# A change to a kernel

A Trainium2 kernel in raw Bass. Each change is traced through the code before it is run; then its result is given, and at the end why.

## The inputs

From the reference program:

~~~python
kernel_name = 'mk_metaformer_d1_conv_nhwc512_r4_4f874f'
~~~

The reference program's inputs, by name, type and shape:

~~~text
x: float32 [8, 16, 16, 128]
L0_conv_w_qkv: float32 [128, 384]
L0_conv_q_gamma: float32 [16]
L0_conv_q_beta: float32 [16]
L0_conv_k_gamma: float32 [16]
L0_conv_k_beta: float32 [16]
L0_ffn_gate_w: float32 [8, 128]
L0_ffn_gate_b: float32 [8]
L0_ffn_w1: float32 [8, 128, 512]
L0_ffn_b1: float32 [8, 512]
L0_ffn_w2: float32 [8, 512, 128]
L0_ffn_b2: float32 [8, 128]
~~~

## The kernel

This version passes the check below. Parts that the changes do not touch are left out, as marked.

~~~python
from contextlib import ExitStack
import numpy as np
import concourse.bass as bass
from concourse import mybir
F32 = mybir.dt.float32
F16 = mybir.dt.float16
BF16 = mybir.dt.bfloat16
I32 = mybir.dt.int32
U16 = mybir.dt.uint16
U32 = mybir.dt.uint32
ALU = mybir.AluOpType
ACT = mybir.ActivationFunctionType
AX = mybir.AxisListType.X
P = 128
HEADS, DH = 8, 16
TOPK = 2
CAP_FACTOR = 1.2
LN_C_EPS, LN_H_EPS, LN_T_EPS = 1e-6, 1e-5, 1e-5
UPPER_DIGITS = (4, 4, 3, 3)
LOWER_DIGITS = (3, 3, 3, 3, 4)
def build(nc, x, w_qkv, q_gamma, q_beta, k_gamma, k_beta, gate_w, gate_b, w1, b1, w2, b2, out):
    B, L, W, C = x.shape
    N = L * W
    T = B * N
    E, _, HID = w1.shape
    NT = T // P
    TPB = N // P
    HC = HID // P
    CAP = int(CAP_FACTOR * T / E)
    CHUNKS = [(c * P, min(P, CAP - c * P)) for c in range(-(-CAP // P))]
    NC = len(CHUNKS)
    LAST, HALF = NC - 1, P // 2
    assert CHUNKS[LAST][1] <= HALF and E % 2 == 0
    TE = NT * E
    ROW = C + 2 * E
    SPILL = (2 + E) * T
    MAJ = 32
    SUB = P // MAJ
    CM = NC * SUB
    GROUPS = ((0, 2), (2, 4), (4, 8))
    PER_PAIR = 2 * NC + 1
    ROUNDS = [(half, sum(ds[i + 1:]), d) for half, ds in enumerate((UPPER_DIGITS, LOWER_DIGITS)) for i, d in enumerate(ds)]
    NR = len(ROUNDS)
    CAND = 2 ** max(d for _, _, d in ROUNDS) - 1
    FAR = 4096.0
    CUTS = (0, 3 * NT // 8, 3 * NT // 4, NT)
    GATHERS_AFTER = (10, 3, 4, 3)
    QUARTERS = [(q * NT // 4, (q + 1) * NT // 4) for q in range(4)]
    X_PARTS = [(0, 1), (1, 2), (2, B // 2), (B // 2, B)]
    def part_of(b):
        return next(n for n, (_, end) in enumerate(X_PARTS) if b < end)
# ... lines 52 to 55 left out
    table = nc.dram_tensor("table", [T, ROW], F32, kind="Internal").ap()
    table_d = table.rearrange("(t p) c -> p t c", p=P)
    parts = nc.dram_tensor("parts", [SPILL + (E // 2 + 1) * P, C], F32, kind="Internal").ap()
    parts_d = parts[0:2 * T, :].rearrange("(k t p) c -> p k t c", k=2, p=P)
    parts_flat = parts[0:2 * T, :].rearrange("(p t) c -> p (t c)", p=P)
    with ExitStack() as ctx:
        def sb(name, shape, dt=F32):
            return ctx.enter_context(nc.sbuf_tensor(name, shape, dt))
        def sem(name):
            return ctx.enter_context(nc.semaphore(name))
# ... lines 66 to 72 left out
        w1_sb = sb("w1_sb", [C, E, HID])
        w2_sb = sb("w2_sb", [P, E, HC, C])
        ident = sb("ident", [P, P])
# ... lines 76 to 93 left out
        own_block = sb("own_block", [P, P // MAJ])
# ... lines 95 to 97 left out
        spread = sb("spread", [P, SUB, P], F16)
# ... lines 99 to 136 left out
        b1T = sb("b1T", [P, E * HC])
# ... lines 138 to 173 left out
        oh_maj = sb("oh_maj", [P, E, MAJ, NT], F16)
        oh_cm = sb("oh_cm", [P, E, CM, NT], F16)
        oh_tok = sb("oh_tok", [P, E, CM, NT], F16)
        grid = [sb(f"grid{g}", [P, SUB, e1 - e0, NC], F16) for g, (e0, e1) in enumerate(GROUPS)]
        index = sb("index", [P, E // 2 * PER_PAIR], U32)
        PAIR_ROWS = 2 * LAST + 1
# ... lines 180 to 182 left out
        xgT = sb("xgT", [C, 2, CAP])
        hid = sb("hid", [P, 2, HC, CAP])
        wb2 = sb("wb2", [P, 2, NC, C])
        y = q_work[:, :, :].rearrange("p a t -> p (a t)")[:, 0:E * LAST * C].rearrange(
            "p (e n c) -> p e n c", e=E, n=LAST)
        xg_rows = xg.bitcast(U32)
        TAILS = E // 2 + 1
# ... lines 190 to 192 left out
        banks = [ctx.enter_context(nc.psum_tensor(f"bank{i}", [P, 512], F32)) for i in range(8)]
        ps_T, ps_q, ps_kv, ps_d, ps_o, ps_T1, ps_qss, misc = banks
        ps_logit = misc[:, 0:TE]
        ps_small = misc[:, 256:512]
        ps_run = banks[1][:, 0:2 * TE]
        ps_h = [banks[1], banks[2], banks[3], banks[4]]
        ps_x = banks[0]
        ps_ys = [banks[5], banks[7]]
        ps_grids = [banks[6], banks[4], banks[7]]
        ps_indexes = [banks[3], banks[5], banks[6]]
        ps_tails = [banks[0], banks[0], banks[4]]
        ps_cnt = banks[7]
        x_in = [sem(f"x_in{n}") for n in range(len(X_PARTS))]
        wqkv_in, vecs_in, gate_in, b_in, w1_in, w2_in = (sem(n) for n in (
            "wqkv_in", "vecs_in", "gate_in", "b_in", "w1_in", "w2_in"))
        pool_step, dve_step = sem("pool_step"), sem("dve_step")
        ident_ready, const_ready, warm_ready = sem("ident_ready"), sem("const_ready"), sem("warm_ready")
        wh_ready, wv_ready, wmean_done, wc_ready, vec_ready, gatec_ready = (
            sem("wh_ready"), sem("wv_ready"), sem("wmean_done"), sem("wc_ready"), sem("vec_ready"), sem("gatec_ready"))
        rows_ready = sem("rows_ready")
        cols_T, cols_ready, eps_ready = sem("cols_T"), sem("cols_ready"), sem("eps_ready")
        gate_T, b1T_done = sem("gate_T"), sem("b1T_done")
        var_ready, std_ready, rstd_ready = sem("var_ready"), sem("std_ready"), sem("rstd_ready")
        T_done, T_copied = sem("T_done"), sem("T_copied")
        q_done, q_copied, kv_done, kv_copied = sem("q_done"), sem("q_copied"), sem("kv_done"), sem("kv_copied")
        qss_done, kqvar_ready, kqstd_ready, kqrstd_ready, kn_ready = (
            sem("qss_done"), sem("kqvar_ready"), sem("kqstd_ready"), sem("kqrstd_ready"), sem("kn_ready"))
        d_done, dots_ready, o_done, o_used, x1_ready = (
            sem("d_done"), sem("dots_ready"), sem("o_done"), sem("o_used"), sem("x1_ready"))
        var2_ready, std2_ready, shift2_ready, x2_ready = (
            sem("var2_ready"), sem("std2_ready"), sem("shift2_ready"), sem("x2_ready"))
        T1_done, T1_copied, logit_done = sem("T1_done"), sem("T1_copied"), sem("logit_done")
        shifted_ready, exp_ready, routed_ready = sem("shifted_ready"), sem("exp_ready"), sem("routed_ready")
        compared, summed, member_ready, run_done = (
            sem("compared"), sem("summed"), sem("member_ready"), sem("run_done"))
        onehot_ready, grid_done, grid_ready, index_done, index_ready = (
            sem("onehot_ready"), sem("grid_done"), sem("grid_ready"), sem("index_done"), sem("index_ready"))
        pair_gathered = [sem(f"pair_gathered{g}") for g in range(E // 2)]
        gathered = [sem(f"gathered{e}") for e in range(E)]
        xgT_done, xgT_ready, h_done, h_ready, y_done, y_ready = (
            sem("xgT_done"), sem("xgT_ready"), sem("h_done"), sem("h_ready"), sem("y_done"), sem("y_ready"))
        table_out, cleared, chosen = sem("table_out"), sem("cleared"), sem("chosen")
        pool_started = sem("pool_started")
        zeros_ready, put_early, put_last = sem("zeros_ready"), sem("put_early"), sem("put_last")
        first_in = [sem(f"first_in{q}") for q in range(4)]
        second_in = [sem(f"second_in{q}") for q in range(4)]
        summed_out, out_done = sem("summed_out"), sem("out_done")
        block = ctx.enter_context(nc.Block())
        def img(b):
            return slice(b * TPB, (b + 1) * TPB)
        def cols(b):
            return slice(b * N, (b + 1) * N)
        def xg_chunk(e, c):
            if c < LAST:
                return xg[:, e // 2, e % 2 * LAST + c, :]
            at = e % 2 * HALF
            return xg[at:at + CHUNKS[LAST][1], e // 2, 2 * LAST, :]
        EARLY_PUTS = LAST * (E - 1) + E // 2
        def tail_of(e):
            return (E // 2, 0) if e == E - 1 else (e // 2, e % 2 * HALF)
        def group_of(e):
            return next((e0, e1) for e0, e1 in GROUPS if e0 <= e < e1)
        def index_at(e, c):
            e0, _ = group_of(e)
            return e0 // 2 * PER_PAIR + (e - e0) * NC + c
        def tail_index_at(e):
            e0, e1 = group_of(e)
            return e0 // 2 * PER_PAIR + (e1 - e0) * NC + (e - e0) // 2
        STEPS = B + 5
        def live(b):
            return 0 <= b < B
        @block.sync
        def _(sp):
            for n, (b0, b1_) in enumerate(X_PARTS):
                part = slice(b0 * TPB, b1_ * TPB)
                sp.dma_start(x_sb[:, part, :], x_d[:, part, :]).then_inc(x_in[n], 16)
                if n == 0:
                    sp.dma_start(wqkv[:, :], w_qkv).then_inc(wqkv_in, 16)
                if n == 1:
                    for k, v in enumerate((q_gamma, q_beta, k_gamma, k_beta)):
                        sp.dma_start(vecs[:, k, :], v.partition_broadcast(P)).then_inc(vecs_in, 16)
                    sp.dma_start(gate_rows[:, :], gate_w).then_inc(gate_in, 16)
            sp.dma_start(gate_bias[:, :], gate_b.partition_broadcast(P)).then_inc(gate_in, 16)
            sp.dma_start(b1_rows[:, :], b1.rearrange("e (c p) -> (e c) p", p=P)).then_inc(b_in, 16)
            sp.dma_start(w1_sb[:, :, :], w1.rearrange("e c h -> c e h")).then_inc(w1_in, 16)
            sp.dma_start(w2_sb[:, :, :, :].rearrange("p e c d -> p (e c) d"),
                         w2.rearrange("e (c p) d -> p (e c) d", p=P)).then_inc(w2_in, 16)
            sp.dma_start(b2_sb[:, :, :].rearrange("p e c -> p (e c)"),
                         b2.rearrange("e c -> (e c)").partition_broadcast(P)).then_inc(b_in, 16)
            sp.wait_ge(zeros_ready, 1)
            for n in range(4):
                sp.dma_start(parts_flat[:, n * 8 * C:(n + 1) * 8 * C], zeros[:, :]).then_inc(cleared, 16)
            sp.wait_ge(x2_ready, NT)
            sp.wait_ge(routed_ready, 2)
            sp.dma_start(table_d, rows[:, :, :]).then_inc(table_out, 16)
            sp.wait_ge(table_out, 16)
            sp.wait_ge(cleared, 64)
            sp.wait_ge(put_early, 16 * EARLY_PUTS)
            for q, (t0, t1) in enumerate(QUARTERS):
                sp.dma_start(first_part[:, t0:t1, :], parts_d[:, 0, t0:t1, :]).then_inc(first_in[q], 16)
            sp.wait_ge(put_last, 16 * NC)
            for q, (t0, t1) in enumerate(QUARTERS):
                sp.dma_start(second_part[:, t0:t1, :], parts_d[:, 1, t0:t1, :]).then_inc(second_in[q], 16)
            for q, (t0, t1) in enumerate(QUARTERS):
                sp.wait_ge(summed_out, q + 1)
                sp.dma_start(out_d[:, t0:t1, :], x1[:, t0:t1, :]).then_inc(out_done, 16)
            sp.wait_ge(out_done, 64)
        @block.gpsimd
        def _(pool):
            steps = [0]
            def link(ins):
                steps[0] += 1
                ins.then_inc(pool_step, 1)
                pool.wait_ge(pool_step, steps[0])
# ... lines 307 to 351 left out
            def scale_k(b):
                def by_head(a):
                    return a.rearrange("p t (h d) -> p t h d", d=DH)
                pool.wait_ge(kv_copied, 4 * b + 2)
                pool.wait_ge(kqrstd_ready, b + 1)
                link(pool.tensor_tensor(by_head(kn[:, img(b), :]), by_head(kv[:, img(b), 0:C]),
                                        kq_rstd[:, img(b), 0, :].unsqueeze(3).broadcast_to([P, TPB, HEADS, DH]), ALU.mult))
                pool.tensor_tensor(by_head(kn[:, img(b), :]), by_head(kn[:, img(b), :]),
                                   vecs[:, 2, :].unsqueeze(1).unsqueeze(1).broadcast_to([P, TPB, HEADS, DH]),
                                   ALU.mult).then_inc(kn_ready, 1)
            def residual(b):
                pool.wait_ge(o_used, b + 1)
                pool.tensor_tensor(x1[:, img(b), :], att[:, img(b), :], xb[:, img(b), :], ALU.add).then_inc(x1_ready, 1)
            pool.memset(zeros[:, :], 0.0).then_inc(zeros_ready, 1)
            pool.memset(y_tail[:, :, :], 0.0)
            pool.iota(tail_rows[:, :], [[P, TAILS]], base=SPILL, channel_multiplier=1)
            pool.iota(third_up[:, :], [[T, E]], base=3 * T, channel_multiplier=0, allow_small_or_imprecise_dtypes=True)
            pool.iota(spill_id[:, :, :], [[P, NT], [T, E]], base=2 * T, channel_multiplier=1,
                      allow_small_or_imprecise_dtypes=True)
            pool.wait_ge(vecs_in, 64)
            pool.tensor_copy(kbeta_rows[:, :, :],
                             vecs[:, 3, :].unsqueeze(1).broadcast_to([P, HEADS, DH])).then_inc(vec_ready, 1)
            for s in range(STEPS):
                if live(s - 3):
# ... lines 376 to 378 left out
            late_constants()
            def gather(e, c):
                pool.wait_ge(index_ready, 2 * GROUPS.index(group_of(e)) + (1 if c < LAST else 2))
                if c < LAST:
                    pool.indirect_dma_start(
                        out=xg_chunk(e, c), out_offset=None, in_=table,
                        in_offset=bass.IndirectOffsetOnAxis(ap=index[:, index_at(e, c):index_at(e, c) + 1], axis=0)).then_inc(gathered[e], 16)
                else:
                    pool.indirect_dma_start(
                        out=xg[:, e // 2, 2 * LAST, :], out_offset=None, in_=table,
                        in_offset=bass.IndirectOffsetOnAxis(ap=index[:, tail_index_at(e):tail_index_at(e) + 1], axis=0)
                    ).then_inc(pair_gathered[e // 2], 16)
            pool.wait_ge(chosen, 1)
            pool.tensor_copy(rows[:, :, C:C + E], g3[:, :, :]).then_inc(routed_ready, 1)
            link(pool.tensor_scalar(choice[:, :, :], choice[:, :, :], float(T), None, ALU.mult))
            link(pool.tensor_tensor(choice[:, :, :], choice[:, :, :],
                                    third_up[:, :].unsqueeze(1).broadcast_to([P, NT, E]), ALU.subtract))
            link(pool.tensor_tensor(choice[:, :, :], choice[:, :, :], g4[:, :, :], ALU.mult))
            link(pool.tensor_tensor(choice[:, :, :], choice[:, :, :], spill_id[:, :, :], ALU.add))
            pool.tensor_copy(rows_index, choice[:, :, :]).then_inc(routed_ready, 1)
            def put(e):
# ... lines 400 to 402 left out
                for c in range(LAST):
                    at = e % 2 * LAST + c
                    pool.wait_ge(y_ready, NC * e + c + 1)
                    pool.indirect_dma_start(
                        out=parts, out_offset=bass.IndirectOffsetOnAxis(
                            ap=xg_rows[:, e // 2, at, C + E + e:C + E + e + 1], axis=0),
                        in_=y[:, e, c, :], in_offset=None).then_inc(done, 16)
                if e % 2 == 1 or e == E - 2:
                    tail, _ = tail_of(e)
                    n = HALF if e >= E - 2 else P
                    pool.wait_ge(y_ready, NC * (e + 1))
                    pool.indirect_dma_start(
                        out=parts, out_offset=bass.IndirectOffsetOnAxis(ap=tail_rows[0:n, tail:tail + 1], axis=0),
                        in_=y_tail[0:n, tail, :], in_offset=None).then_inc(done, 16)
            pool.wait_ge(table_out, 16)
            pool.indirect_dma_start(out=first_gather, out_offset=None, in_=table,
# ... lines 419 to 434 left out
        def _(act):
            def copy_xT(b):
                act.wait_ge(T_done, b + 1)
                act.activation(xT[:, cols(b)], ps_T[:, 0:N], ACT.Copy).then_inc(T_copied, 1)
            def token_std(b):
                act.wait_ge(var_ready, b + 1)
                act.activation(std[:, img(b)], mv[:, img(b), 1], ACT.Sqrt, bias=eps[:, 0:1]).then_inc(std_ready, 1)
            act.wait_ge(eps_ready, 1)
            act.activation(sqrt_first[:, :], eps[:, 0:1], ACT.Sqrt)
            act.wait_ge(wqkv_in, 16)
            act.activation(w_h[:, 2 * C:3 * C], wqkv[:, 2 * C:3 * C], ACT.Copy).then_inc(wv_ready, 1)
            copy_xT(0)
            token_std(0)
            act.wait_ge(vecs_in, 64)
            act.activation(q_rows[:, :, :, :], vecs[0:1, 0:2, :].unsqueeze(2).broadcast_to([1, 2, HEADS, DH]),
                           ACT.Copy).then_inc(rows_ready, 1)
            act.wait_ge(cols_T, 1)
            act.activation(q_cols[:, :], ps_small[:, 0:2], ACT.Copy).then_inc(cols_ready, 1)
            act.wait_ge(cols_ready, 1)
            for s in range(STEPS):
# ... lines 455 to 458 left out
                if live(s):
                    act.wait_ge(q_done, s + 1)
                    act.activation(qsqT[:, cols(s)], ps_q[:, 0:N], ACT.Square).then_inc(q_copied, 1)
                    act.activation(qT[:, cols(s)], ps_q[:, 0:N], ACT.Copy, scale=q_cols[:, 0:1]).then_inc(q_copied, 1)
                if live(s - 1):
                    act.wait_ge(kqvar_ready, s)
                    act.activation(kq_std[:, img(s - 1), :, :], kq_var[:, img(s - 1), :, :], ACT.Sqrt,
                                   bias=zero1[:, :]).then_inc(kqstd_ready, 1)
                if live(s):
                    src = ps_kv[:, :].rearrange("p (t c) -> p t c", t=TPB)
                    act.wait_ge(kv_done, s + 1)
                    act.activation(ksq[:, img(s), :], src[:, :, 0:C], ACT.Square).then_inc(kv_copied, 1)
                    act.activation(kv[:, img(s), 0:C], src[:, :, 0:C], ACT.Copy).then_inc(kv_copied, 1)
                    act.wait_ge(rstd_ready, s + 1)
                    for i in range(TPB):
                        t = s * TPB + i
                        act.activation(kv[:, t, C:2 * C], src[:, i, C:2 * C], ACT.Copy,
                                       scale=rstd[:, t:t + 1]).then_inc(kv_copied, 1)
                if live(s - 4):
                    act.wait_ge(T1_done, s - 3)
                    act.activation(x1T[:, cols(s - 4)], ps_T1[:, 0:N], ACT.Copy).then_inc(T1_copied, 1)
            act.wait_ge(var2_ready, 1)
            act.activation(std2[:, :], mv2[:, :, 1], ACT.Sqrt, bias=eps[:, 1:2]).then_inc(std2_ready, 1)
            act.wait_ge(shifted_ready, 1)
            act.activation(expd[:, :, :], shifted[:, :, :], ACT.Exp).then_inc(exp_ready, 1)
            act.wait_ge(shift2_ready, 1)
            for t in range(NT):
                act.activation(rows[:, t, 0:C], x1[:, t, :], ACT.Identity, bias=shift2[:, t:t + 1],
                               scale=rstd2[:, t:t + 1]).then_inc(x2_ready, 1)
            def tokens_in(e):
                act.wait_ge(xgT_done, e + 1)
                act.activation(xgT[:, e % 2, :], ps_x[:, 0:CAP], ACT.Copy).then_inc(xgT_ready, 1)
            act.activation(gelu_first[:, :], eps[:, 0:1], ACT.Gelu)
            tokens_in(0)
            for e in range(E):
                if e == 1:
                    tokens_in(1)
                for c in range(HC):
                    act.wait_ge(h_done, HC * e + c + 1)
                    if e >= 2 and c == 0:
                        act.wait_ge(y_done, NC * (e - 1))
                    act.activation(hid[:, e % 2, c, :], ps_h[c][:, 0:CAP], ACT.Gelu,
                                   bias=b1T[:, e * HC + c:e * HC + c + 1]).then_inc(h_ready, 1)
        @block.vector
        def _(dve):
            steps = [0]
            def link(ins):
                steps[0] += 1
                ins.then_inc(dve_step, 1)
                dve.wait_ge(dve_step, steps[0])
            def stats(b):
                dve.wait_ge(x_in[part_of(b)], 16)
                for t in range(b * TPB, (b + 1) * TPB):
                    ins = dve.bn_stats(stat[:, t, :], x_sb[:, t, :])
                link(ins)
                for t in range(b * TPB, (b + 1) * TPB):
                    ins = dve.bn_aggr(mv[:, t, :], stat[:, t, :])
                ins.then_inc(var_ready, 1)
            def stats_rest(b):
                dve.wait_ge(var_ready, b + 1)
                dve.tensor_scalar(eps_var[:, img(b)], mv[:, img(b), 1], LN_C_EPS, LN_H_EPS, ALU.add, ALU.mult)
                dve.wait_ge(std_ready, b + 1)
                dve.reciprocal(rstd[:, img(b)], std[:, img(b)]).then_inc(rstd_ready, 1)
# ... lines 522 to 590 left out
            def per_tile(s):
                return s[:, :].unsqueeze(2).broadcast_to([P, NT, E])
# ... lines 593 to 675 left out
            def onehot_tok(g, t0=0, t1=NT):
                e0, e1 = GROUPS[g]
                m, n = e1 - e0, t1 - t0
                link(dve.tensor_tensor(oh_cm[:, e0:e1, :, t0:t1],
                                       cm[:, e0:e1, t0:t1].unsqueeze(2).broadcast_to([P, m, CM, n]),
                                       iota_cm[:, :, t0:t1].unsqueeze(1).broadcast_to([P, m, CM, n]), ALU.is_equal))
                dve.tensor_tensor(oh_tok[:, e0:e1, :, t0:t1].rearrange("p e n t -> p (e n) t"),
                                  oh_cm[:, e0:e1, :, t0:t1].rearrange("p e n t -> p (e n) t"),
                                  token16[:, t0:t1].unsqueeze(1).broadcast_to([P, m * CM, n]), ALU.mult)
            def onehot_maj(g, t0=0, t1=NT):
                e0, e1 = GROUPS[g]
                m, n = e1 - e0, t1 - t0
                dve.tensor_tensor(oh_maj[:, e0:e1, :, t0:t1],
                                  maj[:, e0:e1, t0:t1].unsqueeze(2).broadcast_to([P, m, MAJ, n]),
                                  iota_maj[:, :, t0:t1].unsqueeze(1).broadcast_to([P, m, MAJ, n]),
                                  ALU.is_equal).then_inc(onehot_ready, 1)
            def copy_grid(g):
                e0, e1 = GROUPS[g]
                m = e1 - e0
                rows_of = slice(0, MAJ * m)
                dve.wait_ge(grid_done, g + 1)
                dve.tensor_tensor(grid[g][rows_of, :, :, :],
                                  ps_grids[g][rows_of, 0:CM * m].rearrange("p (e c b) -> p b e c", b=SUB, c=NC),
                                  own_block[rows_of, 0:m].unsqueeze(1).unsqueeze(3).broadcast_to([MAJ * m, SUB, m, NC]),
                                  ALU.mult).then_inc(grid_ready, 1)
            def copy_index(g):
                e0, e1 = GROUPS[g]
                at, n = e0 // 2 * PER_PAIR, (e1 - e0) // 2 * PER_PAIR
                m = e1 - e0
                dve.wait_ge(index_done, 2 * g + 1)
                dve.tensor_copy(index[:, at:at + m * NC], ps_indexes[g][:, 0:m * NC]).then_inc(index_ready, 1)
                dve.wait_ge(index_done, 2 * g + 2)
                dve.tensor_copy(index[:, at + m * NC:at + n], ps_tails[g][:, 0:m // 2]).then_inc(index_ready, 1)
            def tokens_in(e):
                dve.wait_ge(xgT_done, e + 1)
                if e >= 2:
                    dve.wait_ge(h_done, HC * (e - 1))
                dve.tensor_copy(xgT[:, e % 2, :], ps_x[:, 0:CAP]).then_inc(xgT_ready, 1)
            def weigh_bias(e):
                at, last = e % 2 * HALF, CHUNKS[LAST][1]
                tail = slice(at, at + last)
                mine = slice(e % 2 * LAST, (e % 2 + 1) * LAST)
                dve.wait_ge(xgT_done, e + 1)
                if e >= 2:
                    dve.wait_ge(y_ready, NC * (e - 1))
                slot_of, to = tail_of(e)
                dve.tensor_copy(tail_rows[to:to + last, slot_of:slot_of + 1],
                                xg_rows[tail, e // 2, 2 * LAST, C + E + e:C + E + e + 1])
                dve.tensor_tensor(wb2[:, e % 2, 0:LAST, :], b2_sb[:, e, :].unsqueeze(1).broadcast_to([P, LAST, C]),
                                  xg[:, e // 2, mine, C + e:C + e + 1].broadcast_to([P, LAST, C]), ALU.mult)
                link(dve.tensor_scalar(wb2[tail, e % 2, LAST, :], b2_sb[tail, e, :], xg[tail, e // 2, 2 * LAST, C + e:C + e + 1],
                                       None, ALU.mult))
            def tokens_out(e):
                for c, (_, n) in enumerate(CHUNKS):
                    at = e % 2 * HALF if c == LAST else 0
                    own = slice(at, at + n)
                    dve.wait_ge(y_done, NC * e + c + 1)
                    slot_of, to = tail_of(e)
                    target = y[:, e, c, :] if c < LAST else y_tail[to:to + n, slot_of, :]
                    dve.scalar_tensor_tensor(target, ps_ys[(NC * e + c) % 2][own, 0:C],
                                             xg_chunk(e, c)[:, C + e:C + e + 1], wb2[own, e % 2, c, :],
                                             ALU.mult, ALU.add).then_inc(y_ready, 1)
            onehot_tok(0, 0, NT // 2)
            onehot_maj(0, 0, NT // 2)
            onehot_tok(0, NT // 2, NT)
            onehot_maj(0, NT // 2, NT)
            onehot_tok(1)
            copy_grid(0)
            onehot_maj(1)
            copy_index(0)
            onehot_tok(2)
            copy_grid(1)
            onehot_maj(2)
            copy_index(1)
            copy_grid(2)
            copy_index(2)
            dve.wait_ge(b_in, 32)
            weigh_bias(0)
            tokens_out(0)
            weigh_bias(1)
            for e in range(1, E):
                if e + 1 < E:
                    tokens_in(e + 1)
                tokens_out(e)
                if e + 1 < E:
                    weigh_bias(e + 1)
            for q, (t0, t1) in enumerate(QUARTERS):
                dve.wait_ge(first_in[q], 16)
                ins = dve.tensor_tensor(x1[:, t0:t1, :], x1[:, t0:t1, :], first_part[:, t0:t1, :], ALU.add)
            link(ins)
            for q, (t0, t1) in enumerate(QUARTERS):
                dve.wait_ge(second_in[q], 16)
                dve.tensor_tensor(x1[:, t0:t1, :], x1[:, t0:t1, :], second_part[:, t0:t1, :],
                                  ALU.add).then_inc(summed_out, 1)
        @block.tensor
        def _(pe):
            def keep_warm(bank, times, width=512):
                for _ in range(times):
                    pe.matmul(bank[:, 0:width], warm_rhs[:, 0:P], warm_rhs[:, 0:width], start=True, stop=True)
            def transpose_x(b):
                pe.wait_ge(x_in[part_of(b)], 16)
                if b == 0:
                    pe.wait_ge(ident_ready, 1)
                else:
                    pe.wait_ge(T_copied, b)
                for i in range(TPB):
                    ins = pe.transpose(ps_T[:, i * P:(i + 1) * P], x_sb[:, b * TPB + i, :], ident[:, :])
                ins.then_inc(T_done, 1)
            def project(b):
# ... lines 785 to 787 left out
                else:
                    pe.wait_ge(q_copied, 2 * b)
                pe.matmul(ps_q[:, 0:N], w_c[:, 0:C], xT[:, cols(b)], start=True, stop=True).then_inc(q_done, 1)
                if b >= 1:
                    pe.wait_ge(kv_copied, 4 * b)
# ... lines 793 to 797 left out
            def sum_q(b):
                pe.wait_ge(q_copied, 2 * b + 1)
                if b == 0:
                    pe.wait_ge(const_ready, 1)
                else:
                    pe.wait_ge(kqvar_ready, b)
                for i in range(TPB):
                    t = b * TPB + i
                    ins = pe.matmul(ps_qss[:, i * HEADS:(i + 1) * HEADS], qsqT[:, t * P:(t + 1) * P],
                                    head_mask[:, ::DH], start=True, stop=True)
                ins.then_inc(qss_done, 1)
# ... lines 809 to 822 left out
            def attend(b):
                pe.wait_ge(q_copied, 2 * (b + 1))
                pe.wait_ge(dots_ready, b + 1)
                if b >= 1:
                    pe.wait_ge(o_used, b)
                for i in range(TPB):
                    t = b * TPB + i
                    pe.matmul(ps_o[:, i * P:(i + 1) * P], qT[:, t * P:(t + 1) * P], dots[:, b, :],
                              start=True, stop=True)
                pe.matmul(ps_o[:, TPB * P:TPB * P + P], q_cols[:, 1:2].broadcast_to([P, P]), dots[:, b, :],
                          start=True, stop=True).then_inc(o_done, 1)
            def transpose_x1(b):
                pe.wait_ge(x1_ready, b + 1)
                if b >= 1:
                    pe.wait_ge(T1_copied, b)
                for i in range(TPB):
                    ins = pe.transpose(ps_T1[:, i * P:(i + 1) * P], x1[:, b * TPB + i, :], ident[:, :])
                ins.then_inc(T1_done, 1)
            def gate(b):
                pe.wait_ge(T1_copied, b + 1)
                for i in range(TPB):
                    t = b * TPB + i
                    ins = pe.matmul(ps_logit[:, t * E:(t + 1) * E], x1T[:, t * P:(t + 1) * P], gateT[:, :],
                                    start=True, stop=True)
                ins.then_inc(logit_done, 1)
# ... lines 848 to 853 left out
            pe.wait_ge(const_ready, 1)
            pe.matmul(ps_T1[:, 0:3 * C], col_mean[:, :], w_h[:, :], start=True, stop=True).then_inc(wmean_done, 1)
            transpose_x(1)
            pe.wait_ge(rows_ready, 1)
# ... lines 858 to 861 left out
            for s in range(STEPS):
# ... lines 863 to 872 left out
                if s == 2:
                    pe.wait_ge(gatec_ready, 1)
                    pe.wait_ge(cols_ready, 1)
                    pe.transpose(ps_small[:, 8:8 + E], gate_c[:, :], ident[0:E, 0:E]).then_inc(gate_T, 1)
                if live(s - 4):
                    transpose_x1(s - 4)
                if live(s - 5):
                    gate(s - 5)
            pe.wait_ge(b_in, 32)
            pe.transpose(ps_T[:, 0:E * HC], b1_rows[:, :], ident[0:E * HC, 0:E * HC]).then_inc(b1T_done, 1)
            keep_warm(ps_kv, 20)
            pe.wait_ge(const_ready, 2)
# ... lines 885 to 894 left out
            gt, eq = (ps_run[:, k * TE:(k + 1) * TE] for k in range(2))
            all_gt = members[:, 0, :, NT - 1].unsqueeze(2).broadcast_to([P, E, NT])
            pe.wait_ge(member_ready, 1)
            pe.matmul(ps_run, upto[:, :], member[:, :, :, :].rearrange("p k e t -> p (k e t)"), start=True, stop=False)
            pe.matmul(gt, minus_far[:, :], member[:, 0, :, :].rearrange("p e t -> p (e t)"), start=False, stop=False)
            keep_warm(ps_kv, 1)
            pe.wait_ge(member_ready, 2)
            pe.matmul(ps_run, ones16[:, :], members[:, :, :, :].rearrange("p k e t -> p (k e t)"), start=False, stop=False)
            pe.matmul(gt.rearrange("p (e t) -> p e t", e=E), minus16[:, :], all_gt, start=False, stop=False)
            pe.matmul(eq.rearrange("p (e t) -> p e t", e=E), ones16[:, :], all_gt, start=False, stop=True).then_inc(run_done, 1)
            keep_warm(ps_kv, 10)
            def find_tokens(g, t0=0, t1=NT):
                e0, e1 = GROUPS[g]
                pe.wait_ge(onehot_ready, g + 2 if g else 1 + t0 // (NT // 2))
                m = e1 - e0
                majors = oh_maj[:, e0:e1, :, :].rearrange("p e n t -> p (e n) t")
                minors = oh_tok[:, e0:e1, :, :].rearrange("p e n t -> p (e n) t")
                for t in range(t0, t1):
                    ins = pe.matmul(ps_grids[g][0:MAJ * m, 0:CM * m], majors[:, :, t], minors[:, :, t],
                                    start=(t == 0), stop=(t == NT - 1))
                if t1 == NT:
                    ins.then_inc(grid_done, 1)
            def spread_tokens(g):
                e0, e1 = GROUPS[g]
                m = e1 - e0
                n = m * NC
                pe.wait_ge(grid_ready, g + 1)
                for b in range(SUB):
                    ins = pe.matmul(ps_indexes[g][:, 0:n], spread[0:MAJ * m, b, :],
                                    grid[g][0:MAJ * m, b, :, :].rearrange("p e c -> p (e c)"),
                                    start=(b == 0), stop=(b == SUB - 1))
                ins.then_inc(index_done, 1)
                for odd in range(2):
                    half = slice(odd * HALF, (odd + 1) * HALF)
                    for b in range(SUB // 2):
                        ins = pe.matmul(ps_tails[g][half, 0:m // 2], spread[0:MAJ * m, b, 0:HALF],
                                        grid[g][0:MAJ * m, b, odd::2, LAST], start=(b == 0), stop=(b == SUB // 2 - 1))
                ins.then_inc(index_done, 1)
            def tokens_in(e):
                pe.wait_ge(gathered[e], 16 * LAST)
                pe.wait_ge(pair_gathered[e // 2], 16)
                if e >= 1:
                    pe.wait_ge(xgT_ready, e)
                for c, (at, n) in enumerate(CHUNKS):
                    rows_at = e % 2 * HALF if c == LAST else 0
                    own = slice(rows_at, rows_at + n)
                    ins = pe.transpose(ps_x[:, at:at + n], xg_chunk(e, c)[:, 0:C], ident[own, own])
                ins.then_inc(xgT_done, 1)
            def up_chunk(e, c):
                if e >= 1:
                    pe.wait_ge(h_ready, HC * (e - 1) + c + 1)
                pe.matmul(ps_h[c][:, 0:CAP], w1_sb[:, e, c * P:(c + 1) * P], xgT[:, e % 2, :],
                          start=True, stop=True).then_inc(h_done, 1)
            def up(e):
                pe.wait_ge(xgT_ready, e + 1)
                for c in range(HC):
                    up_chunk(e, c)
            def down_chunk(e, k):
                if NC * e + k >= 2:
                    pe.wait_ge(y_ready, NC * e + k - 1)
                at, n = CHUNKS[k]
                y_at = e % 2 * HALF if k == LAST else 0
                for c in range(HC):
                    if k == 0:
                        pe.wait_ge(h_ready, HC * e + c + 1)
                    ins = pe.matmul(ps_ys[(NC * e + k) % 2][y_at:y_at + n, 0:C], hid[:, e % 2, c, at:at + n],
                                    w2_sb[:, e, c, :], start=(c == 0), stop=(c == HC - 1))
                ins.then_inc(y_done, 1)
            def down(e):
                for k in range(NC):
                    down_chunk(e, k)
            find_tokens(0, 0, NT // 2)
            find_tokens(0, NT // 2, NT)
            spread_tokens(0)
            find_tokens(1)
            spread_tokens(1)
            find_tokens(2)
            spread_tokens(2)
            tokens_in(0)
            pe.wait_ge(w1_in, 16)
            pe.wait_ge(w2_in, 16)
            pe.wait_ge(index_ready, 2 * len(GROUPS))
            for e in range(E):
                up(e)
                if e + 1 < E:
                    tokens_in(e + 1)
                down(e)
_INS = ['x', 'L0_conv_w_qkv', 'L0_conv_q_gamma', 'L0_conv_q_beta', 'L0_conv_k_gamma', 'L0_conv_k_beta',
        'L0_ffn_gate_w', 'L0_ffn_gate_b', 'L0_ffn_w1', 'L0_ffn_b1', 'L0_ffn_w2', 'L0_ffn_b2']
def kernel(**inputs):
# ... lines 985 to 990 left out
    for name in _INS:
        a = _np.ascontiguousarray(inputs[name])
        arrays[f"in_{name}_dram"] = a
        args.append(nc.dram_tensor(f"in_{name}_dram", a.shape, _mybir.dt.from_np(a.dtype), kind="ExternalInput").ap())
    shape = inputs['x'].shape
    out = nc.dram_tensor("out_0_dram", shape, _mybir.dt.float32, kind="ExternalOutput").ap()
# ... lines 997 to 1000 left out
~~~

## The check

Each version is built for the chip and then run in the instruction-level simulator with its race detector on. The run must end, and the outputs must be finite and agree with the reference within bounds. A version can fail by a data race, a semaphore race, a deadlock, NaN or inf, wrong values, a read of memory that it has not written, or a refusal by the build. The simulator fills memory that was never written with NaN and refuses most reads of bytes that still belong to an earlier tile.

## Change 1, to the kernel above

~~~diff
--- before.py
+++ after.py
@@ -229,11 +229,13 @@
             sem("onehot_ready"), sem("grid_done"), sem("grid_ready"), sem("index_done"), sem("index_ready"))
         pair_gathered = [sem(f"pair_gathered{g}") for g in range(E // 2)]
         gathered = [sem(f"gathered{e}") for e in range(E)]
+        first_gathered = [sem(f"first_gathered{c}") for c in range(LAST)]
         xgT_done, xgT_ready, h_done, h_ready, y_done, y_ready = (
             sem("xgT_done"), sem("xgT_ready"), sem("h_done"), sem("h_ready"), sem("y_done"), sem("y_ready"))
         table_out, cleared, chosen = sem("table_out"), sem("cleared"), sem("chosen")
         pool_started = sem("pool_started")
         zeros_ready, put_early, put_last = sem("zeros_ready"), sem("put_early"), sem("put_last")
+        majors_zero = sem("majors_zero")
         first_in = [sem(f"first_in{q}") for q in range(4)]
         second_in = [sem(f"second_in{q}") for q in range(4)]
         summed_out, out_done = sem("summed_out"), sem("out_done")
@@ -250,6 +252,17 @@
         EARLY_PUTS = LAST * (E - 1) + E // 2
         def tail_of(e):
             return (E // 2, 0) if e == E - 1 else (e // 2, e % 2 * HALF)
+        def turned(e, c):
+            return c + 1 if e == 0 else NC + e
+        def raised(e, h, c):
+            return HC * c + h + 1 if e == 0 else HC * (NC + e - 1) + h + 1
+        def window(g):
+            e0, e1 = GROUPS[g]
+            return (0, 4) if g < 2 else (e0, e1)
+        def rows_of(g):
+            e0, e1 = GROUPS[g]
+            first = (e0 - window(g)[0]) * MAJ
+            return slice(first, first + (e1 - e0) * MAJ)
         def group_of(e):
             return next((e0, e1) for e0, e1 in GROUPS if e0 <= e < e1)
         def index_at(e, c):
@@ -364,6 +377,7 @@
                 pool.tensor_tensor(x1[:, img(b), :], att[:, img(b), :], xb[:, img(b), :], ALU.add).then_inc(x1_ready, 1)
             pool.memset(zeros[:, :], 0.0).then_inc(zeros_ready, 1)
             pool.memset(y_tail[:, :, :], 0.0)
+            pool.memset(oh_maj[:, 2:4, :, :], 0.0).then_inc(majors_zero, 1)
             pool.iota(tail_rows[:, :], [[P, TAILS]], base=SPILL, channel_multiplier=1)
             pool.iota(third_up[:, :], [[T, E]], base=3 * T, channel_multiplier=0, allow_small_or_imprecise_dtypes=True)
             pool.iota(spill_id[:, :, :], [[P, NT], [T, E]], base=2 * T, channel_multiplier=1,
@@ -382,7 +396,8 @@
                 if c < LAST:
                     pool.indirect_dma_start(
                         out=xg_chunk(e, c), out_offset=None, in_=table,
-                        in_offset=bass.IndirectOffsetOnAxis(ap=index[:, index_at(e, c):index_at(e, c) + 1], axis=0)).then_inc(gathered[e], 16)
+                        in_offset=bass.IndirectOffsetOnAxis(ap=index[:, index_at(e, c):index_at(e, c) + 1], axis=0)
+                    ).then_inc(gathered[e] if e else first_gathered[c], 16)
                 else:
                     pool.indirect_dma_start(
                         out=xg[:, e // 2, 2 * LAST, :], out_offset=None, in_=table,
@@ -485,20 +500,26 @@
             for t in range(NT):
                 act.activation(rows[:, t, 0:C], x1[:, t, :], ACT.Identity, bias=shift2[:, t:t + 1],
                                scale=rstd2[:, t:t + 1]).then_inc(x2_ready, 1)
-            def tokens_in(e):
-                act.wait_ge(xgT_done, e + 1)
-                act.activation(xgT[:, e % 2, :], ps_x[:, 0:CAP], ACT.Copy).then_inc(xgT_ready, 1)
+            def tokens_in(e, c0=0, c1=NC):
+                at, end = CHUNKS[c0][0], sum(CHUNKS[c1 - 1])
+                act.wait_ge(xgT_done, turned(e, c1 - 1))
+                act.activation(xgT[:, e % 2, at:end], ps_x[:, at:end], ACT.Copy).then_inc(xgT_ready, 1)
+            def gelu(e, h, c0=0, c1=NC):
+                at, end = CHUNKS[c0][0], sum(CHUNKS[c1 - 1])
+                act.wait_ge(h_done, raised(e, h, c0))
+                act.activation(hid[:, e % 2, h, at:end], ps_h[h][:, at:end], ACT.Gelu,
+                               bias=b1T[:, e * HC + h:e * HC + h + 1]).then_inc(h_ready, 1)
             act.activation(gelu_first[:, :], eps[:, 0:1], ACT.Gelu)
-            tokens_in(0)
-            for e in range(E):
-                if e == 1:
-                    tokens_in(1)
-                for c in range(HC):
-                    act.wait_ge(h_done, HC * e + c + 1)
-                    if e >= 2 and c == 0:
+            tokens_in(0, 0, 1)
+            for c in range(NC):
+                for h in range(HC):
+                    gelu(0, h, c, c + 1)
+            tokens_in(1)
+            for e in range(1, E):
+                for h in range(HC):
+                    if e >= 2 and h == 0:
                         act.wait_ge(y_done, NC * (e - 1))
-                    act.activation(hid[:, e % 2, c, :], ps_h[c][:, 0:CAP], ACT.Gelu,
-                                   bias=b1T[:, e * HC + c:e * HC + c + 1]).then_inc(h_ready, 1)
+                    gelu(e, h)
         @block.vector
         def _(dve):
             steps = [0]
@@ -692,11 +713,11 @@
             def copy_grid(g):
                 e0, e1 = GROUPS[g]
                 m = e1 - e0
-                rows_of = slice(0, MAJ * m)
+                own, o0 = rows_of(g), e0 - window(g)[0]
                 dve.wait_ge(grid_done, g + 1)
-                dve.tensor_tensor(grid[g][rows_of, :, :, :],
-                                  ps_grids[g][rows_of, 0:CM * m].rearrange("p (e c b) -> p b e c", b=SUB, c=NC),
-                                  own_block[rows_of, 0:m].unsqueeze(1).unsqueeze(3).broadcast_to([MAJ * m, SUB, m, NC]),
+                dve.tensor_tensor(grid[g][own, :, :, :],
+                                  ps_grids[g][own, 0:CM * m].rearrange("p (e c b) -> p b e c", b=SUB, c=NC),
+                                  own_block[own, o0:o0 + m].unsqueeze(1).unsqueeze(3).broadcast_to([MAJ * m, SUB, m, NC]),
                                   ALU.mult).then_inc(grid_ready, 1)
             def copy_index(g):
                 e0, e1 = GROUPS[g]
@@ -706,16 +727,19 @@
                 dve.tensor_copy(index[:, at:at + m * NC], ps_indexes[g][:, 0:m * NC]).then_inc(index_ready, 1)
                 dve.wait_ge(index_done, 2 * g + 2)
                 dve.tensor_copy(index[:, at + m * NC:at + n], ps_tails[g][:, 0:m // 2]).then_inc(index_ready, 1)
+            def first_tokens_in(c):
+                at, n = CHUNKS[c]
+                dve.wait_ge(xgT_done, turned(0, c))
+                dve.tensor_copy(xgT[:, 0, at:at + n], ps_x[:, at:at + n]).then_inc(xgT_ready, 1)
             def tokens_in(e):
-                dve.wait_ge(xgT_done, e + 1)
-                if e >= 2:
-                    dve.wait_ge(h_done, HC * (e - 1))
+                dve.wait_ge(xgT_done, turned(e, LAST))
+                dve.wait_ge(h_done, raised(e - 2, HC - 1, LAST))
                 dve.tensor_copy(xgT[:, e % 2, :], ps_x[:, 0:CAP]).then_inc(xgT_ready, 1)
             def weigh_bias(e):
                 at, last = e % 2 * HALF, CHUNKS[LAST][1]
                 tail = slice(at, at + last)
                 mine = slice(e % 2 * LAST, (e % 2 + 1) * LAST)
-                dve.wait_ge(xgT_done, e + 1)
+                dve.wait_ge(xgT_done, turned(e, LAST))
                 if e >= 2:
                     dve.wait_ge(y_ready, NC * (e - 1))
                 slot_of, to = tail_of(e)
@@ -735,6 +759,7 @@
                     dve.scalar_tensor_tensor(target, ps_ys[(NC * e + c) % 2][own, 0:C],
                                              xg_chunk(e, c)[:, C + e:C + e + 1], wb2[own, e % 2, c, :],
                                              ALU.mult, ALU.add).then_inc(y_ready, 1)
+            dve.wait_ge(majors_zero, 1)
             onehot_tok(0, 0, NT // 2)
             onehot_maj(0, 0, NT // 2)
             onehot_tok(0, NT // 2, NT)
@@ -744,11 +769,13 @@
             onehot_maj(1)
             copy_index(0)
             onehot_tok(2)
+            onehot_maj(2)
             copy_grid(1)
-            onehot_maj(2)
             copy_index(1)
             copy_grid(2)
             copy_index(2)
+            for c in range(1, NC):
+                first_tokens_in(c)
             dve.wait_ge(b_in, 32)
             weigh_bias(0)
             tokens_out(0)
@@ -907,10 +934,11 @@
                 e0, e1 = GROUPS[g]
                 pe.wait_ge(onehot_ready, g + 2 if g else 1 + t0 // (NT // 2))
                 m = e1 - e0
-                majors = oh_maj[:, e0:e1, :, :].rearrange("p e n t -> p (e n) t")
+                w0, w1 = window(g)
+                majors = oh_maj[:, w0:w1, :, :].rearrange("p e n t -> p (e n) t")
                 minors = oh_tok[:, e0:e1, :, :].rearrange("p e n t -> p (e n) t")
                 for t in range(t0, t1):
-                    ins = pe.matmul(ps_grids[g][0:MAJ * m, 0:CM * m], majors[:, :, t], minors[:, :, t],
+                    ins = pe.matmul(ps_grids[g][:, 0:CM * m], majors[:, :, t], minors[:, :, t],
                                     start=(t == 0), stop=(t == NT - 1))
                 if t1 == NT:
                     ins.then_inc(grid_done, 1)
@@ -918,45 +946,57 @@
                 e0, e1 = GROUPS[g]
                 m = e1 - e0
                 n = m * NC
+                own = rows_of(g)
                 pe.wait_ge(grid_ready, g + 1)
                 for b in range(SUB):
-                    ins = pe.matmul(ps_indexes[g][:, 0:n], spread[0:MAJ * m, b, :],
-                                    grid[g][0:MAJ * m, b, :, :].rearrange("p e c -> p (e c)"),
+                    ins = pe.matmul(ps_indexes[g][:, 0:n], spread[own, b, :],
+                                    grid[g][own, b, :, :].rearrange("p e c -> p (e c)"),
                                     start=(b == 0), stop=(b == SUB - 1))
                 ins.then_inc(index_done, 1)
                 for odd in range(2):
                     half = slice(odd * HALF, (odd + 1) * HALF)
                     for b in range(SUB // 2):
-                        ins = pe.matmul(ps_tails[g][half, 0:m // 2], spread[0:MAJ * m, b, 0:HALF],
-                                        grid[g][0:MAJ * m, b, odd::2, LAST], start=(b == 0), stop=(b == SUB // 2 - 1))
+                        ins = pe.matmul(ps_tails[g][half, 0:m // 2], spread[own, b, 0:HALF],
+                                        grid[g][own, b, odd::2, LAST], start=(b == 0), stop=(b == SUB // 2 - 1))
                 ins.then_inc(index_done, 1)
+            def turn_chunk(e, c):
+                at, n = CHUNKS[c]
+                rows_at = e % 2 * HALF if c == LAST else 0
+                own = slice(rows_at, rows_at + n)
+                return pe.transpose(ps_x[:, at:at + n], xg_chunk(e, c)[:, 0:C], ident[own, own])
+            def first_tokens_in(c):
+                if c < LAST:
+                    pe.wait_ge(first_gathered[c], 16)
+                else:
+                    pe.wait_ge(pair_gathered[0], 16)
+                turn_chunk(0, c).then_inc(xgT_done, 1)
+            def first_up(c, h0, h1):
+                at, n = CHUNKS[c]
+                pe.wait_ge(xgT_ready, turned(0, c))
+                for h in range(h0, h1):
+                    pe.matmul(ps_h[h][:, at:at + n], w1_sb[:, 0, h * P:(h + 1) * P], xgT[:, 0, at:at + n],
+                              start=True, stop=True).then_inc(h_done, 1)
             def tokens_in(e):
                 pe.wait_ge(gathered[e], 16 * LAST)
                 pe.wait_ge(pair_gathered[e // 2], 16)
-                if e >= 1:
-                    pe.wait_ge(xgT_ready, e)
-                for c, (at, n) in enumerate(CHUNKS):
-                    rows_at = e % 2 * HALF if c == LAST else 0
-                    own = slice(rows_at, rows_at + n)
-                    ins = pe.transpose(ps_x[:, at:at + n], xg_chunk(e, c)[:, 0:C], ident[own, own])
+                pe.wait_ge(xgT_ready, turned(e - 1, LAST))
+                for c in range(NC):
+                    ins = turn_chunk(e, c)
                 ins.then_inc(xgT_done, 1)
-            def up_chunk(e, c):
-                if e >= 1:
-                    pe.wait_ge(h_ready, HC * (e - 1) + c + 1)
-                pe.matmul(ps_h[c][:, 0:CAP], w1_sb[:, e, c * P:(c + 1) * P], xgT[:, e % 2, :],
-                          start=True, stop=True).then_inc(h_done, 1)
             def up(e):
-                pe.wait_ge(xgT_ready, e + 1)
-                for c in range(HC):
-                    up_chunk(e, c)
+                pe.wait_ge(xgT_ready, turned(e, LAST))
+                for h in range(HC):
+                    pe.wait_ge(h_ready, raised(e - 1, h, LAST))
+                    pe.matmul(ps_h[h][:, 0:CAP], w1_sb[:, e, h * P:(h + 1) * P], xgT[:, e % 2, :],
+                              start=True, stop=True).then_inc(h_done, 1)
             def down_chunk(e, k):
                 if NC * e + k >= 2:
                     pe.wait_ge(y_ready, NC * e + k - 1)
                 at, n = CHUNKS[k]
                 y_at = e % 2 * HALF if k == LAST else 0
                 for c in range(HC):
-                    if k == 0:
-                        pe.wait_ge(h_ready, HC * e + c + 1)
+                    if k == 0 or e == 0:
+                        pe.wait_ge(h_ready, raised(e, c, k))
                     ins = pe.matmul(ps_ys[(NC * e + k) % 2][y_at:y_at + n, 0:C], hid[:, e % 2, c, at:at + n],
                                     w2_sb[:, e, c, :], start=(c == 0), stop=(c == HC - 1))
                 ins.then_inc(y_done, 1)
@@ -969,12 +1009,21 @@
             find_tokens(1)
             spread_tokens(1)
             find_tokens(2)
-            spread_tokens(2)
-            tokens_in(0)
             pe.wait_ge(w1_in, 16)
             pe.wait_ge(w2_in, 16)
+            first_tokens_in(0)
+            spread_tokens(2)
+            first_up(0, 0, HC // 2)
+            first_tokens_in(1)
+            first_up(0, HC // 2, HC)
+            first_up(1, 0, HC // 2)
+            first_tokens_in(LAST)
+            first_up(1, HC // 2, HC)
+            first_up(LAST, 0, HC)
             pe.wait_ge(index_ready, 2 * len(GROUPS))
-            for e in range(E):
+            tokens_in(1)
+            down(0)
+            for e in range(1, E):
                 up(e)
                 if e + 1 < E:
                     tokens_in(e + 1)
~~~

### Trace

1. The hunks in order.
 - Semaphores: `first_gathered[c]` for c in 0..LAST-1, and `majors_zero`.
 - Helpers: `turned`, `raised`, `window`, `rows_of`.
 - Pool: a memset of `oh_maj[:, 2:4]`; expert 0's gathers increment `first_gathered[c]`.
 - ACT: `tokens_in` and `gelu` by chunk for expert 0.
 - DVE: `copy_grid` uses `rows_of(g)`; `first_tokens_in` is added; waits are renumbered; `onehot_maj(2)` moves ahead of `copy_grid(1)`; a `majors_zero` wait is added.
 - PE `find_tokens` and `spread_tokens`: window of majors, all 128 output rows, row slices `own`.
 - PE main: `turn_chunk`, `first_tokens_in` and `first_up` replace the first `tokens_in(0)` and `up(0)`. `first_tokens_in(0)` stands before `spread_tokens(2)`. The `index_ready` wait stands after all `first_up` calls.

2. Sizes. GROUPS gives E = 8. `parts_flat` is covered by 4 pieces of 8*C columns, so 2*NT = 32, NT = 16 and T = 2048. CAP = int(1.2*2048/8) = 307, so CHUNKS = (0,128), (128,128), (256,51), with NC = 3 and LAST = 2. `ps_h` has four banks, so HC = 4.

3. Window and rows. `rows_of(0)` is 0:64, `rows_of(1)` is 64:128 and `rows_of(2)` is 0:128. For g = 1, `own_block[64:128, 2:4]` picks the matching blocks and `spread[64:128, ...]` meets `grid[1][64:128, ...]` on the same partitions. Both operands start at 64, a legal row position. Rows outside `own` are written by the matmul but read by nobody. How `spread` is filled is left out; group 2 already uses all its rows as equivalent blocks.

4. Does group 0 read unwritten majors? `majors = oh_maj[:, 0:4]` includes 2:4, which the pool memset zeroes. DVE waits `majors_zero` >= 1 before `onehot_maj(0)`, and PE waits `onehot_ready`, so the zeros come first. `onehot_maj(1)` overwrites 2:4 after `copy_grid(0)`, which waits `grid_done` >= 1, hence after group 0's last matmul. Both directions are ordered.

5. Moving `onehot_maj(2)`. It writes `oh_maj[:, 4:8]`, which only `find_tokens(2)` reads. Its increment is still the fourth of `onehot_ready`, and `find_tokens(2)` waits for 4. The slices are right. The side effect is that PE may enter `find_tokens(2)` before DVE has run `copy_grid(1)` or `copy_index(1)`; step 7 uses this.

6. Counts. `xgT_done`: chunks of expert 0 give 1, 2, 3, then `tokens_in(1)` gives 4 = turned(1, LAST). `xgT_ready`: ACT gives 1, DVE 2 and 3, ACT 4. PE waits for each value before producing the next transpose, so the two writers cannot overtake one another. `h_done`: (c=0,h=0) is 1, (1,0) is 5, (2,3) is 12, and expert 1 begins at 13 = HC*3+0+1. The GELU loop increments `h_ready` in the same order. For the last expert, `raised(7,3,...)` = 4*9+4 = 40 = 12 + 7*4. The counts agree.

7. Bank 0. `ps_tails = [banks[0], banks[0], banks[4]]` and `ps_x = banks[0]` are unchanged. `spread_tokens(1)` writes `banks[0][:, 0:1]` and raises `index_done` to 4. DVE then reads it in `copy_index(1)`: `dve.tensor_copy(index[...], ps_tails[g][:, 0:m // 2])`. PE continues with `find_tokens(2)`, the weight waits and `first_tokens_in(0)`, which transposes chunk 0 into `ps_x[:, 0:128]`, column 0 included.
 Does anything hold that transpose until the copy has read? `find_tokens(2)` waits `onehot_ready` 4, which comes from before `copy_grid(1)`. `spread_tokens(1)` waits `grid_ready` 2, also before the copy. `first_gathered[0]` comes from `gather(0,0)`, whose own wait is `index_ready` >= 1, the first copy of group 0. In the earlier version `tokens_in(0)` followed `spread_tokens(2)`, whose wait for `grid_ready` 3 placed `copy_index(1)` first, because DVE runs `copy_grid(2)` after it. That link is no longer ahead of the transpose. The pool's gather order is left out, so an earlier queue entry with a larger wait cannot be excluded from the printed lines; none is shown.

8. Bank 4. `ps_h[3]` is `banks[4]`, and so is `ps_tails[2]`. `spread_tokens(2)` writes `banks[4][:, 0:4//2]`, and `copy_index(2)` reads it after `index_done` 6. PE then runs `first_up(0, 0, 2)` into banks 1 and 2, `first_tokens_in(1)`, and `first_up(0, 2, 4)`, whose h = 3 matmul writes `banks[4][:, 0:128]` with `start=True`.
 Is that write held behind `copy_index(2)`? Its waits are `xgT_ready` >= 1, raised by ACT from `xgT_done` 1, and `first_gathered[1]`, whose gather waits `index_ready` >= 1. Neither passes through DVE's group 2 copy. The line that used to guard it, `pe.wait_ge(index_ready, 2 * len(GROUPS))`, stood before `up(0)`; it now comes after every `first_up`. `first_up(1, ...)` would be ordered, since it needs `xgT_ready` 2 from DVE's `first_tokens_in(1)`, which follows `copy_index(2)`, but the chunk 0 call precedes it. So a PE write and a DVE read of the same PSUM bytes are unordered.

9. GELU against `first_up(1, ...)`. ACT reads `ps_h[h][:, 0:128]` in `gelu(0, h, 0, 1)` once `h_done` >= h+1. PE writes `ps_h[h][:, 128:256]` after `xgT_ready` >= 2, with no wait on `h_ready`. The columns are disjoint, but the bank and all quadrants are shared. The Trainium skill's PSUM page says a TensorE write and a ScalarE read in one bank and quadrant at once collide even on disjoint columns. This is a third unordered pair.

10. Deadlock. `first_tokens_in(0)` before `spread_tokens(2)` needs only a group 0 gather. `copy_grid(2)` waits `grid_done` 3, already issued by PE ahead of that point. The tail gather of pair 0 needs `index_ready` 2. No cycle appears in the printed lines.

11. Weighing. Banks 0 and 4 each lost the wait that ordered a DVE copy before a PE overwrite, and the chunked GELU shares banks with the next matmuls. If an overwrite won, the token indices would be spoiled as well, but the missing order exists whoever wins. The detector should object first, so a data race on PSUM is forecast.

Verdict before the run: it fails with a data race (chance of passing: 6 in 100).

### Result

The version failed with a data race.

~~~text
PsumBankConflict: PSUM bank conflict (core 0): DVE READ(bank0) and the earlier PE WRITE(bank0) both use PSUM bank 0, partitions 0-31, and nothing orders them: the earlier instruction is PE instruction #463 and engine DVE is only synchronized with PE instructions through #446.
Prior Instruction I-1877 :  PE Matmult wait:S[first_gathered0]>=16 out=[dt.float32@bank0_set:[[512, 128], [1, 128]]] in=[dt.float32@ident_set:[[128, 128], [1, 128]], dt.float32@kv_set:[[4096, 128], [1, 128]]] start_tensor_calc=True stop_tensor_calc=True is_transpose=True tile_size=(128, 128) tile_position=(0, 0)  update:S[xgT_done]++1
Current Instruction I-1100 : DVE TensorCopy wait:S[index_done]>=4 out=[dt.uint32@index_set+13:[[28, 128], [1, 1]]] in=[dt.float32@bank0_set:[[512, 128], [1, 1]]]  update:S[index_ready]++1
~~~

## Trying a fix

Step 7 holds. PE #463 is chunk 0's transpose into bank 0 (`first_gathered0`>=16), and the DVE read is `copy_index(1)` (`index_done`>=4). PE must wait for `index_ready` 4. Steps 8 and 9 need the same care: `index_ready` 6 before bank 4, and `h_ready` before each shared-bank rewrite.

~~~diff
--- before.py
+++ after.py
@@ -975,4 +975,6 @@
                 pe.wait_ge(xgT_ready, turned(0, c))
                 for h in range(h0, h1):
+                    if c >= 1:
+                        pe.wait_ge(h_ready, raised(0, h, c - 1))
                     pe.matmul(ps_h[h][:, at:at + n], w1_sb[:, 0, h * P:(h + 1) * P], xgT[:, 0, at:at + n],
                               start=True, stop=True).then_inc(h_done, 1)
@@ -1012,8 +1014,10 @@
             pe.wait_ge(w1_in, 16)
             pe.wait_ge(w2_in, 16)
+            pe.wait_ge(index_ready, 4)
             first_tokens_in(0)
             spread_tokens(2)
             first_up(0, 0, HC // 2)
             first_tokens_in(1)
+            pe.wait_ge(index_ready, 2 * len(GROUPS))
             first_up(0, HC // 2, HC)
             first_up(1, 0, HC // 2)
@@ -1021,5 +1025,4 @@
             first_up(1, HC // 2, HC)
             first_up(LAST, 0, HC)
-            pe.wait_ge(index_ready, 2 * len(GROUPS))
             tokens_in(1)
             down(0)
~~~

Index copies now precede the writes to banks 0 and 4. For chunks 1 and 2, `h_ready` values 1 to 8 put each GELU before the next write to its bank. The awaited copies and GELUs depend only on PE work already issued, so no cycle appears. The remaining risk is another fault hidden behind the first, perhaps in left-out pool order or the new row slices. A pass is likely. Chance of passing: 86 in 100.

The patched version passed the check.

The pass confirms that the `index_ready` 4 wait removes the reported conflict, in the simulator and not on a chip. It cures that fault and keeps the chunked expert 0. The waits for `index_ready` 6 and `h_ready` follow from the code, but no run tested either alone. The former also holds h = 2, though only h = 3 uses bank 4. Given up are the transpose's run ahead of `copy_index(1)` and each GELU's overlap with the next matmul in its bank.

## Why change 1 failed

The rule is from the Trainium skill's PSUM page: TensorE and VectorE must not be in one bank and quadrant at once. Before the change, `spread_tokens(2)` and its `grid_ready` wait stood ahead of every transpose into `ps_x` and so protected group 1's tail copy. A chip could be harmed too: if the two accesses meet, that page reports `PSUM_COLLISION` and wrong reads, and a late read would take transposed data as indices.

The trace in hindsight. The forecast was right. Step 7 decided it; its doubt over the left-out gather order is settled, as nothing there orders the pair.

Step 5 is false in "The side effect is that PE may enter `find_tokens(2)` before DVE has run `copy_grid(1)`": PE reaches it after `spread_tokens(1)`, which waits `grid_ready` 2, so `copy_grid(1)` has run. Nor is running ahead of `copy_index(1)` new: `onehot_maj(2)` already stood before it.

The faults of steps 8 and 9 were never reported by a run, since the first conflict ended the only failing one. The fault of step 9 follows from the printed waits; that of step 8 also rests on the left-out order of the gathers, which could hold back `first_gathered[1]`. The patched version orders both pairs.

To carry over. When PE work is moved earlier past a block whose wait also ordered another engine's read, list every tensor that shares a PSUM bank and quadrant with the moved work and find, for each pending read or write by another engine, a wait that still precedes the new write.
